# A change to a kernel

A Trainium2 kernel in Tile for eight cores. Each change is traced through the code before it is run; then its result is given, and at the end why.

## The reference

~~~python
import numpy as np
import jax
import jax.numpy as jnp
def _softmax(x, axis=-1):
    return jax.nn.softmax(x, axis=axis)
def _gelu(x):
    return jax.nn.gelu(x, approximate=True)
def _silu(x):
    return jax.nn.silu(x)
def _sigmoid(x):
    return jax.nn.sigmoid(x)
def _layernorm(x, axis=-1, eps=1e-05):
    m = jnp.mean(x, axis=axis, keepdims=True)
    v = jnp.var(x, axis=axis, keepdims=True)
    return (x - m) / jnp.sqrt(v + eps)
def _scatter_add(tgt, idx, src, axis=0):
    return tgt.at[idx].add(src)
def _segment_sum(src, seg, n):
    return jax.ops.segment_sum(src, seg, n)
kernel_name = 'mk_xattn_ffn_d1_seqx_r4_b64dce'
def setup_float32(seed: int=0):
    np.random.seed(seed)
    _w = jnp.asarray
    def _rec_inputs():
        import jax
        import jax.numpy as jnp
        _rk = jax.random.key(0)
        x = -0.0002928 + 1 * jax.random.normal(jax.random.fold_in(_rk, 1), (8, 512, 256), jnp.float32)
        _lenS = 512 - jax.random.randint(jax.random.fold_in(_rk, 7), (8,), 0, max(1, 512 // 4) + 1, jnp.int32)
        _lenS2 = 512 - jax.random.randint(jax.random.fold_in(_rk, 8), (8,), 0, max(1, 512 // 4) + 1, jnp.int32)
        _ctx_1024P = jax.random.normal(jax.random.fold_in(_rk, 11), (8, 16, 256), jnp.float32)
        _ctx_1024c = jax.random.dirichlet(jax.random.fold_in(_rk, 511), 0.3 * jnp.ones((16,), jnp.float32), (8, 512))
        _ctx_1024t = jnp.einsum('bsk,bkd->bsd', _ctx_1024c, _ctx_1024P)
        _ctx_1024t = _ctx_1024t * jax.lax.rsqrt(jnp.mean(jnp.square(_ctx_1024t)) + 1e-12) * 0.953939
        ctx_1024 = -1.39393e-06 + 0.999914 * (_ctx_1024t + 0.3 * jax.random.normal(jax.random.fold_in(_rk, 611), (8, 512, 256), jnp.float32))
        return (x, ctx_1024)
    x, ctx_1024 = _rec_inputs()
    def _L0_xattn_setup():
        import jax, jax.numpy as jnp
        import numpy as np
        import math
        NUM_HEADS = 16
        SIZE = 256
        HEAD_SIZE = SIZE // NUM_HEADS
        B, S = (2, 512)
        def _split_heads(x):
            b, s, _ = x.shape
            return x.reshape(b, s, NUM_HEADS, HEAD_SIZE).transpose(0, 2, 1, 3)
        key = jax.random.key(0)
        ks = jax.random.split(key, 11)
        sc = 1.0 / math.sqrt(SIZE)
        inp = {'q': jax.random.normal(ks[0], (B, S, SIZE), dtype=jnp.float32), 'k': jax.random.normal(ks[1], (B, S, SIZE), dtype=jnp.float32), 'v': jax.random.normal(ks[2], (B, S, SIZE), dtype=jnp.float32), 'Wq': jax.random.normal(ks[3], (SIZE, SIZE), dtype=jnp.float32) * sc, 'bq': jax.random.normal(ks[4], (SIZE,), dtype=jnp.float32) * sc, 'Wk': jax.random.normal(ks[5], (SIZE, SIZE), dtype=jnp.float32) * sc, 'bk': jax.random.normal(ks[6], (SIZE,), dtype=jnp.float32) * sc, 'Wv': jax.random.normal(ks[7], (SIZE, SIZE), dtype=jnp.float32) * sc, 'bv': jax.random.normal(ks[8], (SIZE,), dtype=jnp.float32) * sc, 'Wo': jax.random.normal(ks[9], (SIZE, SIZE), dtype=jnp.float32) * sc, 'bo': jax.random.normal(ks[10], (SIZE,), dtype=jnp.float32) * sc}
        return inp
    _L0_xattn_all = _L0_xattn_setup()
    _L0_xattn_in = {k: v for k, v in _L0_xattn_all.items() if k in ('Wq', 'bq', 'Wk', 'bk', 'Wv', 'bv', 'Wo', 'bo')}
    del _L0_xattn_all
    def _L0_ffn_setup():
        import jax, jax.numpy as jnp
        import numpy as np
        NUM_GEMMS = 8
        HIDDEN = 256
        INTER = 1024
        key = jax.random.key(0)
        k_x, k_w1, k_b1, k_w2, k_b2 = jax.random.split(key, 5)
        x = jax.random.normal(k_x, (8, 512, HIDDEN), dtype=jnp.float32)
        s1 = 1.0 / np.sqrt(HIDDEN)
        s2 = 1.0 / np.sqrt(INTER)
        W1 = jax.random.uniform(k_w1, (NUM_GEMMS, INTER, HIDDEN), jnp.float32, -s1, s1)
        b1 = jax.random.uniform(k_b1, (NUM_GEMMS, INTER), jnp.float32, -s1, s1)
        W2 = jax.random.uniform(k_w2, (NUM_GEMMS, HIDDEN, INTER), jnp.float32, -s2, s2)
        b2 = jax.random.uniform(k_b2, (NUM_GEMMS, HIDDEN), jnp.float32, -s2, s2)
        return {'x': x, 'W1': W1, 'b1': b1, 'W2': W2, 'b2': b2}
    _L0_ffn_all = _L0_ffn_setup()
    _L0_ffn_in = {k: v for k, v in _L0_ffn_all.items() if k in ('W1', 'b1', 'W2', 'b2')}
    del _L0_ffn_all
    return {'x': x, 'ctx_1024': ctx_1024, 'L0_xattn_Wq': _L0_xattn_in['Wq'], 'L0_xattn_bq': _L0_xattn_in['bq'], 'L0_xattn_Wk': _L0_xattn_in['Wk'], 'L0_xattn_bk': _L0_xattn_in['bk'], 'L0_xattn_Wv': _L0_xattn_in['Wv'], 'L0_xattn_bv': _L0_xattn_in['bv'], 'L0_xattn_Wo': _L0_xattn_in['Wo'], 'L0_xattn_bo': _L0_xattn_in['bo'], 'L0_ffn_W1': _L0_ffn_in['W1'], 'L0_ffn_b1': _L0_ffn_in['b1'], 'L0_ffn_W2': _L0_ffn_in['W2'], 'L0_ffn_b2': _L0_ffn_in['b2']}
def reference_float32(x, ctx_1024, L0_xattn_Wq, L0_xattn_bq, L0_xattn_Wk, L0_xattn_bk, L0_xattn_Wv, L0_xattn_bv, L0_xattn_Wo, L0_xattn_bo, L0_ffn_W1, L0_ffn_b1, L0_ffn_W2, L0_ffn_b2):
    import jax
    import jax.numpy as jnp
    def _L0_xattn_ref(q, k, v, Wq, bq, Wk, bk, Wv, bv, Wo, bo):
        import jax, jax.numpy as jnp
        import numpy as np
        import math
        NUM_HEADS = 16
        SIZE = 256
        HEAD_SIZE = SIZE // NUM_HEADS
        B, S = (2, 512)
        def _split_heads(x):
            b, s, _ = x.shape
            return x.reshape(b, s, NUM_HEADS, HEAD_SIZE).transpose(0, 2, 1, 3)
        qh = _split_heads(q @ Wq.T + bq) / math.sqrt(HEAD_SIZE)
        kh = _split_heads(k @ Wk.T + bk)
        vh = _split_heads(v @ Wv.T + bv)
        scores = jnp.einsum('bhqd,bhkd->bhqk', qh, kh)
        attn = jax.nn.softmax(scores, axis=-1)
        ctx = jnp.einsum('bhqk,bhkd->bhqd', attn, vh)
        ctx = ctx.transpose(0, 2, 1, 3).reshape(q.shape[0], -1, SIZE)
        return ctx @ Wo.T + bo
    def _L0_ffn_ref(x, W1, b1, W2, b2):
        import jax, jax.numpy as jnp
        import numpy as np
        NUM_GEMMS = 8
        HIDDEN = 256
        INTER = 1024
        orig_shape = x.shape
        token_num = int(np.prod(orig_shape[:-1]))
        m = token_num // NUM_GEMMS
        xg = x.reshape(NUM_GEMMS, m, HIDDEN)
        h1 = jnp.einsum('gmh,goh->gmo', xg, W1) + b1[:, None, :]
        h2 = jnp.einsum('gmo,gho->gmh', h1, W2) + b2[:, None, :]
        return h2.reshape(orig_shape)
    x = x + _L0_xattn_ref(_layernorm(x, axis=-1), ctx_1024, ctx_1024, L0_xattn_Wq, L0_xattn_bq, L0_xattn_Wk, L0_xattn_bk, L0_xattn_Wv, L0_xattn_bv, L0_xattn_Wo, L0_xattn_bo)
    x = x + _L0_ffn_ref(_layernorm(x, axis=-1), L0_ffn_W1, L0_ffn_b1, L0_ffn_W2, L0_ffn_b2)
    return x
_drawn_inputs = setup_float32
def setup_float32(seed=0):
    import zlib
    import numpy as np
    out = dict(_drawn_inputs(seed))
    spreads = {}
    factors = {'L0_xattn_bq': 4.595, 'L0_xattn_bk': 8.0, 'L0_ffn_b1': 3.302, 'L0_ffn_b2': 3.791}
    for name, (base, spread) in spreads.items():
        noise = np.random.default_rng([zlib.crc32(name.encode()), seed]).standard_normal(out[name].shape)
        drawn = base * np.exp(spread * noise) if base else spread * noise
        out[name] = jnp.asarray(drawn.astype(out[name].dtype))
    for name, factor in factors.items():
        out[name] = (out[name] * factor).astype(out[name].dtype)
    return out
def setup_inputs():
    return {k: jnp.asarray(v).astype(jnp.bfloat16) for k, v in setup_float32(0).items()}
def reference(**inputs):
    out = reference_float32(**{k: v.astype(jnp.float32) for k, v in inputs.items()})
    return jax.tree.map(lambda v: v.astype(jnp.bfloat16), out)
~~~

## The kernel

This version passes the check below.

~~~python
from concourse import bass, mybir
from concourse.replica_groups import get_cc_xor_peer_info
BF = mybir.dt.bfloat16
F32 = mybir.dt.float32
I32 = mybir.dt.int32
ACTF = mybir.ActivationFunctionType
ALU = mybir.AluOpType
AX = mybir.AxisListType
ET = mybir.EngineType
PE, ACT, DVE, POOL, SP = ET.PE, ET.Activation, ET.DVE, ET.Pool, ET.SP
NH, HD, S, D, DI = 16, 16, 512, 256, 1024
KT = 4
NC = 4
LN_EPS = 1e-5
HP = HD + 1
SAFE_SQ = -1.0
IF_SLOT = 13
RING = 48
def input_shard_spec():
    cores = ("core_a", "core_b", "hbm")
    return {
        "x": (cores, None, None),
        "ctx_1024": (cores, None, None),
        "L0_ffn_W1": (cores, None, None),
        "L0_ffn_b1": (cores, None),
        "L0_ffn_W2": (cores, None, None),
        "L0_ffn_b2": (cores, None),
    }
def kernel(tc, ins, outs):
    nc = tc.nc
    out = outs[0]
    x_d, ctx_d = ins["x"], ins["ctx_1024"]
    wq_d, wk_d, wv_d, wo_d = (ins["L0_xattn_W" + k] for k in "qkvo")
    bq_d, bk_d, bv_d, bo_d = (ins["L0_xattn_b" + k] for k in "qkvo")
    w1_d, b1_d, w2_d, b2_d = (ins["L0_ffn_" + k] for k in ("W1", "b1", "W2", "b2"))
    with (
        tc.sbuf_pool(name="sb", bufs=1) as sb,
        tc.sbuf_pool(name="wk", bufs=2) as wk,
        tc.psum_pool(name="ps", bufs=1) as ps,
    ):
        T = lambda shape, name, dt=BF: sb.tile(shape, dt, name=name)
        recv = [T([128, 7, D], f"recv{c}") for c in range(NC)]
        osb = [T([128, D], f"osb{c}") for c in range(NC)]
        bank = lambda n, k, name: ps.tile([128, n, 512], F32, name=name, offset=2048 * k)
        P = [ps.tile([128, 512], F32, name=f"p{k}", offset=2048 * k) for k in range(6)]
        pv = ps.tile([128, 512], F32, name="pv", offset=2048 * 6)
        m0 = ps.tile([128, 512], F32, name="m0", offset=2048 * 7)
        sc = [bank(3, 0, "sc0"), bank(3, 3, "sc1")]
        spare = NH * HP
        pvx = pv[:, spare:512]
        def bf(t):
            return t.bitcast(BF)
        ctxn, xn_nat = T([128, KT, D], "ctxn"), T([128, NC, D], "xn_nat")
        wqn, wkn, wvn, won = (T([128, 2, D], f"w{k}n") for k in "qkvo")
        w1n, w2n = T([128, 8, D], "w1n"), T([128, 2, DI], "w2n")
        brow = T([12, 128], "brow")
        b1r, bvr, bor = T([128, DI], "b1r"), T([128, D], "bvr"), T([128, D], "bor")
        ident, zer, blk = T([128, 128], "ident"), T([128, 512], "zer"), T([128, 4], "blk")
        wkT, wqT = T([128, 2, NH, 32], "wkT"), T([128, 2, NH, 32], "wqT")
        v_aug = T([128, KT, NH, HP], "v_aug")
        nhalf = T([128, NC], "nhalf", F32)
        ctxT, kT, qT = T([128, 2, S], "ctxT"), T([128, 4, S], "kT"), T([128, NC, 4, 128], "qT")
        bcol = T([128, 12], "bcol", F32)
        mv1, ve1, rs1 = T([128, NC, 2], "mv1", F32), T([128, NC], "ve1", F32), T([128, NC], "rs1", F32)
        xln, xT, xbT = T([128, NC, D], "xln"), T([128, NC, 2, 128], "xT"), T([128, NC, 2, 128], "xbT")
        wvT, w2T, weff = T([128, 2, D], "wvT"), T([128, 8, D], "w2T"), T([128, 2, D], "weff")
        cen = T([128, 256], "cen")
        wg = T([128, 2, 512], "wg")
        ri = T([128, 2, 512], "ri")
        beffb, beff = T([128, 2, 128], "beffb"), T([128, D], "beff", F32)
        xb = T([128, NC - 1, D], "xb", F32)
        ksq, qsq = T([128, 4, S], "ksq"), T([128, 4, S], "qsq")
        exu = T([128, RING, 512], "exu")
        cn = [T([128, NH, HD], f"cn{c}") for c in range(NC)]
        cT = [T([128, 2, 128], f"cT{c}") for c in range(NC)]
        flag, nm = T([1, 1], "flag", I32), T([128, 2], "nm")
        xv = x_d[0].rearrange("(p t) d -> p t d", t=NC)
        w3 = lambda w: w[:, :].rearrange("(o p) d -> p o d", p=128)
        row = lambda b: b.rearrange("(a d) -> a d", a=1)
        browp = brow[:].rearrange("r (j e) -> r j e", e=32)
        nc.sync.dma_start(out=xn_nat[:, 0, :], in_=xv[:, 0, :])
        nc.scalar.dma_start(out=wkn[:], in_=w3(wk_d))
        nc.sync.dma_start(out=ctxn[:], in_=ctx_d[0].rearrange("(p t) d -> p t d", t=KT))
        nc.vector.memset(zer[:], 0.0)
        nc.vector.memset(brow[:], 0.0)
        nc.gpsimd.memset(ident[:], 0.0)
        nc.gpsimd.affine_select(
            out=ident[:], in_=ident[:], compare_op=ALU.not_equal, fill=1.0, base=0,
            pattern=[[-1, 128]], channel_multiplier=1,
        )
        nc.vector.memset(browp[0:4, :, HD : HD + 1], 1.0)
        nc.sync.dma_start(out=wqn[:], in_=w3(wq_d))
        nc.scalar.dma_start(out=browp[0:4, :, 0:HD], in_=bk_d[:].rearrange("(g j d) -> g j d", j=4, d=HD))
        nc.sync.dma_start(out=browp[4:8, :, 0:HD], in_=bq_d[:].rearrange("(g j d) -> g j d", j=4, d=HD))
        for w in (wkT, wqT):
            for kb in range(2):
                nc.vector.memset(w[:, kb, :, :], 0.0)
        nc.gpsimd.memset(nhalf[:], -0.5)
        nc.sync.dma_start(out=xn_nat[:, 1:NC, :], in_=xv[:, 1:NC, :])
        nc.sync.dma_start(out=wvn[:], in_=w3(wv_d))
        nc.sync.dma_start(out=bvr[:], in_=row(bv_d[:]).to_broadcast([128, D]))
        nc.sync.dma_start(out=w2n[:], in_=w2_d[0].rearrange("(o p) d -> p o d", p=128))
        nc.sync.dma_start(out=brow[8:10, :], in_=bo_d[:].rearrange("(k p) -> k p", p=128))
        nc.sync.dma_start(out=brow[10:12, :], in_=b2_d[0].rearrange("(k p) -> k p", p=128))
        nc.sync.dma_start(out=w1n[:], in_=w1_d[0].rearrange("(k p) d -> p k d", p=128))
        nc.sync.dma_start(out=won[:], in_=w3(wo_d))
        nc.sync.dma_start(out=bor[:], in_=row(bo_d[:]).to_broadcast([128, D]))
        nc.sync.dma_start(out=b1r[:], in_=b1_d[0:1, :].to_broadcast([128, DI]))
        def tr(dst, src):
            p = src.shape[0]
            nc.tensor.transpose(dst, src, ident[0:p, 0:p])
        def warm(n, dst):
            w = dst.shape[-1]
            for _ in range(n):
                nc.tensor.matmul(dst, zer[:, 0:128], zer[:, 0:w], start=True, stop=True)
        def ln1_stats(c):
            st = wk.tile([128, 6], F32, name="st1")
            nc.vector.bn_stats(st[:], xn_nat[:, c, :])
            nc.vector.bn_aggr(mv1[:, c, :], st[:])
        def ln1_rstd(c0, c1):
            nc.vector.tensor_scalar(ve1[:, c0:c1], mv1[:, c0:c1, 1], LN_EPS, None, op0=ALU.add)
            nc.gpsimd.tensor_tensor(rs1[:, c0:c1], ve1[:, c0:c1], nhalf[:, c0:c1], op=ALU.pow)
        def ln1_apply(c):
            nc.vector.tensor_scalar(
                xln[:, c, :], xn_nat[:, c, :], mv1[:, c, 0:1], rs1[:, c : c + 1],
                op0=ALU.subtract, op1=ALU.mult,
            )
        def w_tr(dst, wn, o):
            for kb in range(2):
                tr(dst[:, kb * 128 : (kb + 1) * 128], wn[:, o, kb * 128 : (kb + 1) * 128])
        def w_evac(dst, o, src):
            nc.vector.tensor_copy(
                dst[:, :, 8 * o : 8 * o + 8, 0:HD], src.rearrange("p (k h d) -> p k h d", k=2, d=HD)
            )
        def w_tr4(dst, wn):
            for kb in range(2):
                for o in range(2):
                    tr(dst[:, kb * 256 + o * 128 : kb * 256 + (o + 1) * 128], wn[:, o, kb * 128 : (kb + 1) * 128])
        heads = lambda w, kb, g: w[:, kb, 4 * g : 4 * g + 4, :].rearrange("p h d -> p (h d)")
        def k_project(g, b, act=False):
            for kb in range(2):
                nc.tensor.matmul(b, heads(wkT, kb, g), ctxT[:, kb, :], start=kb == 0, stop=kb == 1)
            if act:
                nc.scalar.activation(kT[:, g, :], b, ACTF.Identity, bias=bcol[:, g : g + 1])
            else:
                nc.vector.tensor_scalar(kT[:, g, :], b, bcol[:, g : g + 1], None, op0=ALU.add)
        def q_mms(c, g, b):
            for kb in range(2):
                nc.tensor.matmul(
                    b[:, g * 128 : (g + 1) * 128], heads(wqT, kb, g), xT[:, c, kb, :], start=kb == 0, stop=kb == 1
                )
        def q_evac(c, g0, g1, b):
            nc.vector.tensor_tensor(
                qT[:, c, g0:g1, :], b[:, g0 * 128 : g1 * 128].rearrange("p (g t) -> p g t", t=128),
                bcol[:, 4 + g0 : 4 + g1].unsqueeze(2).to_broadcast([128, g1 - g0, 128]), op=ALU.add,
            )
        groups = [list(range(u, min(u + 3, NC * NH))) for u in range(0, NC * NH, 3)]
        NG = len(groups)
        def scores(i):
            for kt in range(KT):
                for s, u in enumerate(groups[i]):
                    c, h = divmod(u, NH)
                    g, j = divmod(h, 4)
                    r = slice(32 * j, 32 * j + HP)
                    nc.tensor.matmul(
                        sc[i % 2][:, s, kt * 128 : (kt + 1) * 128],
                        kT[r, g, kt * 128 : (kt + 1) * 128], qT[r, c, g, :],
                        start=True, stop=True,
                    )
        def expo(i):
            n, u = len(groups[i]), groups[i][0] % RING
            nc.scalar.activation(exu[:, u : u + n, :], sc[i % 2][:, 0:n, :], ACTF.Exp, scale=0.25)
        def pv_unit(u):
            h = u % NH
            for kt in range(KT):
                nc.tensor.matmul(
                    pv[:, h * HP : (h + 1) * HP], exu[:, u % RING, kt * 128 : (kt + 1) * 128],
                    v_aug[:, kt, h, :], start=kt == 0, stop=kt == KT - 1,
                )
        def norm(c, h0, h1, src=None, dst=None):
            n = h1 - h0
            src = pv[:, h0 * HP : h1 * HP] if src is None else src
            dst = cn[c][:, h0:h1, :] if dst is None else dst
            v = src.rearrange("p (h d) -> p h d", d=HP)
            rc = wk.tile([128, NH], F32, name="rc")
            nc.vector.reciprocal(rc[:, 0:n], v[:, :, HD])
            nc.vector.tensor_tensor(
                dst, v[:, :, 0:HD], rc[:, 0:n].unsqueeze(2).to_broadcast([128, n, HD]), op=ALU.mult
            )
        man = tc.manual_schedule(engines={PE, ACT, DVE, POOL})
        man.__enter__()
        warm(6, P[3][:])
        ln1_stats(0)
        ln1_rstd(0, 1)
        ct = [bf(P[0][:])[:, 0:512], bf(P[1][:])[:, 0:512]]
        for kb in range(2):
            for t in range(KT):
                tr(ct[kb][:, t * 128 : (t + 1) * 128], ctxn[:, t, kb * 128 : (kb + 1) * 128])
            nc.scalar.copy(ctxT[:, kb, :], ct[kb])
        ln1_apply(0)
        p2, p4 = bf(P[2][:]), bf(P[4][:])
        w_tr(p2[:, 0:256], wkn, 0)
        w_evac(wkT, 0, p2[:, 0:256])
        x_ps = bf(m0[:])
        for kb in range(2):
            tr(x_ps[:, kb * 128 : (kb + 1) * 128], xln[:, 0, kb * 128 : (kb + 1) * 128])
        nc.vector.tensor_copy(xT[:, 0, :, :], x_ps[:, 0:256].rearrange("p (k t) -> p k t", k=2))
        wq_ps = bf(pv[:])
        w_tr(wq_ps[:, 0:256], wqn, 0)
        w_evac(wqT, 0, wq_ps[:, 0:256])
        tr(p2[:, 0:8], brow[0:8, :])
        nc.scalar.copy(bcol[:, 0:8], p2[:, 0:8])
        for half, b in ((0, P[4]), (1, P[5])):
            for kb in range(2):
                nc.tensor.matmul(
                    b[:, 0:256], heads(wkT, kb, 0), ctxT[:, kb, half * 256 : (half + 1) * 256],
                    start=kb == 0, stop=kb == 1,
                )
        q_mms(0, 0, m0[:])
        for half, b in ((0, P[4]), (1, P[5])):
            nc.scalar.activation(
                kT[:, 0, half * 256 : (half + 1) * 256], b[:, 0:256], ACTF.Identity, bias=bcol[:, 0:1]
            )
        q_evac(0, 0, 1, m0[:])
        k_project(1, P[3][:], act=True)
        q_mms(0, 1, pv[:])
        q_evac(0, 1, 2, pv[:])
        w_tr(p4[:, 0:256], wkn, 1)
        w_tr(p4[:, 256:512], wqn, 1)
        w_evac(wkT, 1, p4[:, 0:256])
        w_evac(wqT, 1, p4[:, 256:512])
        outv = out[:, :, :].rearrange("b (p t) d -> t p b d", t=NC)
        def gather(cc, c):
            for arm in tc.SwitchCoreId([POOL, SP]):
                rank = arm.logical % 8
                if rank == 0:
                    total = 0
                    for r in range(1, 8):
                        base = (arm.logical % 128) + r
                        total += get_cc_xor_peer_info(base, r, node_id_4=arm.node_id_4).peer_dma_mask.bit_count()
                    nc.sync.dma_start(out=outv[c, :, 0, :], in_=osb[c][:])
                    if c == 0:
                        cc.wait_entry_barrier(synchronizes=[r[:] for r in recv])
                    cc.wait_inc(cc.sems[c], total, acquire=[recv[c][:]])
                    nc.sync.dma_start(out=outv[c, :, 1:8, :], in_=recv[c][:])
                else:
                    peer = get_cc_xor_peer_info(arm.logical % 128, rank, node_id_4=arm.node_id_4)
                    cc.remote_dma(
                        recv[c][:, rank - 1, :], osb[c][:], remote_sem=cc.sems[c],
                        pid=peer.peer_pid, routing_id=peer.peer_routing_id,
                        dma_engine_mask=peer.peer_dma_mask,
                    )
        def j_fill(n, dst):
            return lambda: warm(n, dst)
        def j_stats(c):
            return lambda: ln1_stats(c)
        def j_rstd(c0, c1):
            return lambda: ln1_rstd(c0, c1)
        def j_k(g, b):
            return lambda: k_project(g, b[:])
        def j_q0(b):
            def f():
                q_mms(0, 2, b[:])
                q_mms(0, 3, b[:])
                q_evac(0, 2, 4, b[:])
            return f
        def j_apply(c0, c1):
            def f():
                for c in range(c0, c1):
                    ln1_apply(c)
            return f
        def j_xt(c0, c1, b):
            def f():
                p = bf(b[:])
                for c in range(c0, c1):
                    for kb in range(2):
                        k = (c - c0) * 2 + kb
                        tr(p[:, k * 128 : (k + 1) * 128], xln[:, c, kb * 128 : (kb + 1) * 128])
                nc.vector.tensor_copy(
                    xT[:, c0:c1, :, :],
                    p[:, 0 : (c1 - c0) * 256].rearrange("p (c k t) -> p c k t", c=c1 - c0, k=2),
                )
            return f
        def j_q(c, b):
            def f():
                for g in range(4):
                    q_mms(c, g, b[:])
                q_evac(c, 0, 4, b[:])
            return f
        def j_wv(b):
            def f():
                p = bf(b[:])
                w_tr4(p, wvn)
                nc.vector.tensor_copy(wvT[:], p[:, 0:512].rearrange("p (k d) -> p k d", k=2))
            return f
        def j_v(half, b):
            def f():
                for t2 in range(2):
                    t = half * 2 + t2
                    for kb in range(2):
                        nc.tensor.matmul(
                            b[:, t2 * 256 : (t2 + 1) * 256], ctxT[:, kb, t * 128 : (t + 1) * 128], wvT[:, kb, :],
                            start=kb == 0, stop=kb == 1,
                        )
                nc.vector.tensor_tensor(
                    v_aug[:, half * 2 : half * 2 + 2, :, 0:HD],
                    b[:].rearrange("p (t h d) -> p t h d", t=2, d=HD),
                    bvr[:].rearrange("p (h d) -> p h d", d=HD).unsqueeze(1).to_broadcast([128, 2, NH, HD]),
                    op=ALU.add,
                )
            return f
        def j_w2(kh, b):
            def f():
                p = bf(b[:])
                for k in range(4):
                    for o in range(2):
                        kk = kh * 4 + k
                        tr(p[:, k * 256 + o * 128 : k * 256 + (o + 1) * 128], w2n[:, o, kk * 128 : (kk + 1) * 128])
                for k2 in range(2):
                    nc.vector.tensor_copy(
                        w2T[:, kh * 4 + 2 * k2 : kh * 4 + 2 * k2 + 2, :],
                        p[:, k2 * 512 : (k2 + 1) * 512].rearrange("p (k d) -> p k d", k=2),
                    )
            return f
        def j_weff(ib, kh, b):
            def f():
                for k in range(4 * kh, 4 * kh + 4):
                    nc.tensor.matmul(
                        b[:, ib * 256 : (ib + 1) * 256], w1n[:, k, ib * 128 : (ib + 1) * 128],
                        w2T[:, k, :], start=k == 0, stop=k == 7,
                    )
                if ib == 1 and kh == 1:
                    nc.vector.tensor_copy(weff[:], b[:].rearrange("p (k d) -> p k d", k=2))
            return f
        def j_wc(b):
            def f():
                for ib in range(2):
                    for kb in range(2):
                        z = 128 * (kb != ib)
                        nc.tensor.matmul(
                            b[:, ib * 256 : (ib + 1) * 256], cen[:, z : z + 128], weff[:, kb, :],
                            start=kb == 0, stop=kb == 1,
                        )
                nc.vector.tensor_copy(ri[:, :, 256:512], b[:].rearrange("p (k d) -> p k d", k=2))
            return f
        def j_wo(b):
            def f():
                p = bf(b[:])
                w_tr4(p, won)
                nc.vector.tensor_copy(wg[:, :, 0:256], p[:, 0:512].rearrange("p (k d) -> p k d", k=2))
            return f
        def j_g(b):
            def f():
                for ib in range(2):
                    for mk in range(2):
                        nc.tensor.matmul(
                            b[:, ib * 256 : (ib + 1) * 256], won[:, mk, ib * 128 : (ib + 1) * 128],
                            ri[:, mk, 256:512], start=mk == 0, stop=mk == 1,
                        )
                nc.vector.tensor_copy(wg[:, :, 256:512], b[:].rearrange("p (k d) -> p k d", k=2))
            return f
        def j_bc():
            p = bf(pvx)[:, 0:12]
            tr(p, brow[:])
            nc.vector.tensor_copy(bcol[:, 8:12], p[:, 8:12])
        def j_xb():
            nc.gpsimd.tensor_tensor(
                xb[:], xn_nat[:, 0 : NC - 1, :], bor[:].unsqueeze(1).to_broadcast([128, NC - 1, D]), op=ALU.add
            )
        bcs = T([128, 2], "bcs", F32)
        def j_bias(o):
            def f():
                junk = wk.tile([128, DI], BF, name="junk")
                nc.vector.tensor_tensor_reduce(
                    junk[:], w2n[:, o, :], b1r[:], 1.0, 0.0, ALU.mult, ALU.add, bcs[:, o : o + 1]
                )
            return f
        def j_bias2():
            nc.gpsimd.tensor_tensor(bcs[:], bcs[:], bcol[:, 10:12], op=ALU.add)
            nc.gpsimd.tensor_copy(beffb[:], bcs[:].unsqueeze(2).to_broadcast([128, 2, 128]))
        def j_beff():
            for o in range(2):
                b = pvx[:, 0:128]
                nc.tensor.matmul(b, beffb[:, o, :], ident[:], start=True, stop=True)
                nc.vector.tensor_copy(beff[:, o * 128 : (o + 1) * 128], b)
        def j_xbt(b):
            def f():
                p = bf(b[:])
                for kb in range(2):
                    for c in range(NC):
                        k = kb * NC + c
                        tr(p[:, k * 128 : (k + 1) * 128], xn_nat[:, c, kb * 128 : (kb + 1) * 128])
                for kb in range(2):
                    nc.vector.tensor_scalar(
                        xbT[:, :, kb, :], p[:, kb * 512 : (kb + 1) * 512].rearrange("p (c t) -> p c t", c=NC),
                        bcol[:, 8 + kb : 9 + kb], None, op0=ALU.add,
                    )
            return f
        def j_ksq(g0, g1):
            return lambda: nc.gpsimd.tensor_tensor(ksq[:, g0:g1], kT[:, g0:g1], kT[:, g0:g1], op=ALU.mult)
        def j_qsq(c0, c1):
            def f():
                q = qT[:, c0:c1].rearrange("p c g t -> p c (g t)")
                nc.gpsimd.tensor_tensor(qsq[:, c0:c1, :], q, q, op=ALU.mult)
            return f
        def j_n1(a, src):
            def f():
                for g in range(4):
                    for t in range(4):
                        k = a * 64 + (g * 4 + t) * 4
                        nc.tensor.matmul(
                            pvx[:, k : k + 4], src[:, g, t * 128 : (t + 1) * 128], blk[:], start=True, stop=True
                        )
                nc.vector.tensor_reduce(nm[:, a : a + 1], pvx[:, a * 64 : a * 64 + 64], axis=AX.X, op=ALU.max)
            return f
        def j_n2():
            p = bf(pvx)
            for a in range(2):
                tr(p[0:1, a * 128 : (a + 1) * 128], nm[:, a : a + 1])
            n2 = wk.tile([1, 2], F32, name="n2")
            nc.vector.tensor_reduce(
                n2[:], p[0:1, 0:256].rearrange("p (a n) -> p a n", a=2), axis=AX.X, op=ALU.max
            )
            nc.vector.tensor_scalar(
                flag[:], n2[:, 0:1], n2[:, 1:2], SAFE_SQ, op0=ALU.mult, op1=ALU.is_gt
            )
        def t_tr(c, kb, b):
            tr(b[:, kb * 128 : (kb + 1) * 128], cn[c][:, 8 * kb : 8 * kb + 8, :].rearrange("p h d -> p (h d)"))
        def j_t1(c, b):
            def f():
                for kb in range(2):
                    t_tr(c, kb, bf(b[:]))
                nc.vector.tensor_copy(cT[c][:], bf(b[:])[:, 0:256].rearrange("p (k t) -> p k t", k=2))
            return f
        def t_rstd(x2):
            st = wk.tile([128, 6], F32, name="st2")
            mv = wk.tile([128, 2], F32, name="mv2")
            rs = wk.tile([128, 1], F32, name="rs2")
            ve = wk.tile([128, 1], F32, name="ve2")
            nc.vector.bn_stats(st[:], x2)
            nc.vector.bn_aggr(mv[:], st[:])
            nc.vector.tensor_scalar(ve[:], mv[:, 1:2], LN_EPS, None, op0=ALU.add)
            nc.gpsimd.tensor_tensor(rs[:], ve[:], nhalf[:, 0:1], op=ALU.pow)
            return rs
        def t_last(c, b, rs, x2b):
            nc.vector.scalar_tensor_tensor(
                osb[c][:], b[:, 256:512], rs[:, 0:1], x2b[:], op0=ALU.mult, op1=ALU.add
            )
        pend = {}
        def j_t2(c, b):
            def f():
                for kb in range(2):
                    nc.tensor.matmul(b[:], cT[c][:, kb, :], wg[:, kb, :], start=kb == 0, stop=False)
                for kb in range(2):
                    nc.tensor.matmul(
                        b[:, 256:512], xbT[:, c, kb, :], ri[:, kb, 256:512], start=False, stop=kb == 1
                    )
                x2 = wk.tile([128, D], F32, name="x2")
                x2b = wk.tile([128, D], F32, name="x2b")
                nc.vector.tensor_tensor(x2[:], b[:, 0:256], xb[:, c, :], op=ALU.add)
                nc.gpsimd.tensor_tensor(x2b[:], x2[:], beff[:], op=ALU.add)
                pend[c] = (b, t_rstd(x2[:]), x2b)
            return f
        def j_t3(c, cc):
            def f():
                t_last(c, *pend[c])
                gather(cc, c)
            return f
        def row_max_shift():
            nmx = wk.tile([128, NH], F32, name="nmx")
            neg, qs = T([128, NH, 32], "neg"), T([128, 4, 128], "qs")
            nc.vector.memset(neg[:], 0.0)
            with tc.For_i(0, NC, 1) as c:
                qc = qT[:, bass.ds(c, 1), :, :].rearrange("p c g t -> p (c g) t")
                nc.vector.tensor_copy(qs[:], qc)
                for h in range(NH):
                    g, j = divmod(h, 4)
                    r = slice(32 * j, 32 * j + HD)
                    b = sc[1][:, h % 3, :]
                    nc.tensor.matmul(b, qs[r, g, :], kT[r, g, :], start=True, stop=True)
                    nc.vector.tensor_reduce(nmx[:, h : h + 1], b, axis=AX.X, op=ALU.max)
                nc.vector.tensor_scalar(neg[:, :, HD], nmx[:], -1.0, None, op0=ALU.mult)
                p = bf(sc[0][:, 0, :])
                for g in range(4):
                    tr(p[:, g * 128 : (g + 1) * 128], neg[:, 4 * g : 4 * g + 4, :].rearrange("p h d -> p (h d)"))
                nc.vector.tensor_tensor(qc, qs[:], p[:, 0:512].rearrange("p (g t) -> p g t", g=4), op=ALU.add)
        def redo(i):
            exv = exu[:].rearrange("p (c g j) (k q) -> p c g j k q", c=3, g=4, k=KT)
            ks, qs3 = T([128, S], "ks"), T([128, 3, 128], "qs3")
            vs, es = T([128, KT, 4, HP], "vs"), T([128, 2, 4, KT, 128], "es")
            vg = v_aug[:].rearrange("p t (g j) d -> p t g j d", j=4)
            with tc.For_i(0, 4, 1) as g:
                nc.vector.tensor_copy(ks[:], kT[:, bass.ds(g, 1), :].rearrange("p a s -> p (a s)"))
                nc.vector.tensor_copy(qs3[:], qT[:, 0:3, bass.ds(g, 1), :].rearrange("p c a t -> p c (a t)"))
                nc.vector.tensor_copy(vs[:], vg[:, :, bass.ds(g, 1), :, :].rearrange("p t a j d -> p t (a j) d"))
                for j in range(4):
                    r = slice(32 * j, 32 * j + HP)
                    for kp in range(2):
                        k = slice(2 * kp, 2 * kp + 2)
                        for k2 in range(2):
                            kt = 2 * kp + k2
                            nc.tensor.matmul(
                                sc[kp][:, k2, 0:384], ks[r, kt * 128 : (kt + 1) * 128], qs3[r, :, :],
                                start=True, stop=True,
                            )
                        src = sc[kp][:, 0:2, 0:384].rearrange("p k (c q) -> p k c q", c=3)
                        for c in range(3):
                            dst = es[:, c, j, k, :] if c < 2 else exv[:, c, bass.ds(g, 1), j, k, :].rearrange(
                                "p a k q -> p (a k) q"
                            )
                            nc.scalar.activation(dst, src[:, :, c, :], ACTF.Exp, scale=0.25)
                for c in range(2):
                    z = 4 * c * HP
                    for j in range(4):
                        for kt in range(KT):
                            nc.tensor.matmul(
                                m0[:, z + j * HP : z + (j + 1) * HP], es[:, c, j, kt, :], vs[:, kt, j, :],
                                start=kt == 0, stop=kt == KT - 1,
                            )
                for c in range(2):
                    cg = cn[c][:].rearrange("p (g j) d -> p g j d", j=4)
                    z = 4 * c * HP
                    norm(c, 0, 4, m0[:, z : z + 4 * HP], cg[:, bass.ds(g, 1), :, :].rearrange("p a j d -> p (a j) d"))
            scores(i + 1)
        with tc.collective(
            replica_groups=[list(range(8))], shared_outs=[r[:] for r in recv], sems=NC
        ) as cc:
            nc.vector.memset(v_aug[:, :, :, HD], 1.0)
            nc.gpsimd.memset(blk[:], 0.0)
            for j in range(4):
                nc.gpsimd.memset(blk[32 * j : 32 * j + HD, j : j + 1], 1.0)
            nc.gpsimd.memset(ri[:, :, 0:256], 0.0)
            for kb in range(2):
                nc.gpsimd.tensor_copy(ri[:, kb, kb * 128 : (kb + 1) * 128], ident[:])
            nc.gpsimd.memset(cen[:], -1.0 / D)
            nc.gpsimd.tensor_tensor(cen[:, 0:128], cen[:, 0:128], ident[:], op=ALU.add)
            jobs = {
                -1: [j_stats(1), j_rstd(1, 2)],
                0: [j_k(2, m0), j_q0(pv), j_apply(1, 2), j_fill(2, m0[:]), j_xt(1, 2, m0), j_ksq(0, 2)],
                1: [j_k(3, pv), j_q(1, m0), j_wv(pv), j_ksq(2, 4)],
                2: [j_v(0, m0), j_fill(2, pv[:]), j_stats(2), j_stats(3), j_rstd(2, 4)],
                3: [j_v(1, pv), j_fill(1, m0[:]), j_w2(0, m0), j_qsq(0, 2)],
                4: [j_apply(2, 4), j_w2(1, m0), j_fill(1, pv[:]), j_xt(2, 4, pv)],
                5: [j_q(2, m0)],
                6: [j_q(3, m0), j_qsq(2, 4), j_xb],
                7: [j_weff(0, 0, m0)],
                8: [j_weff(0, 1, m0), j_bias(0)],
                9: [j_weff(1, 0, m0), j_bias(1)],
                10: [j_weff(1, 1, m0), j_bias2],
                11: [j_wc(m0)],
                12: [j_wo(m0)],
                13: [j_g(m0)],
                14: [j_xbt(m0)],
                15: [j_t1(0, m0)],
                16: [j_t2(0, m0)],
                17: [j_t3(0, cc), j_t1(1, m0)],
                18: [j_t2(1, m0)],
                19: [j_t3(1, cc), j_t1(2, m0)],
                20: [j_t2(2, m0)],
            }
            late = {6: [j_bc], 7: [j_n1(0, ksq)], 9: [j_n1(1, qsq)], 10: [j_n2], 14: [j_beff]}
            fills = {5: 1, 6: 1, 12: 2, 15: 3, 17: 3, 19: 3}
            first = 5
            done = {"u": 0}
            def pv_step(limit, most):
                n = 0
                while done["u"] < limit and n < most:
                    u = done["u"]
                    pv_unit(u)
                    n += 1
                    done["u"] += 1
                    if u % NH == NH - 1 and u < NC * NH - 1:
                        norm(u // NH, 0, NH)
                        break
                return n
            def upto(i):
                u = groups[i][0] if i < NG else NC * NH
                return min(u, 2 * NH) if i < IF_SLOT else u
            halfway = []
            scores(0)
            for job in jobs[-1]:
                job()
            for i in range(NG - 1):
                expo(i)
                scores(i + 1)
                if i == IF_SLOT - 1:
                    v = nc.values_load(flag[0:1, 0:1], engines=[PE, ACT, DVE, POOL, SP], min_val=0, max_val=1)
                if i == IF_SLOT:
                    assert done["u"] == 2 * NH and groups[i][-1] < 3 * NH
                    with tc.If(v > 0):
                        row_max_shift()
                        redo(i)
                for job in jobs.get(i, ()):
                    job()
                if i >= first:
                    warm(fills.get(i, 0), pvx)
                    pv_step(upto(i), 4)
                for job in late.get(i, ()):
                    job()
                if done["u"] >= 3 * NH + 8 and not halfway:
                    halfway.append(i)
                    norm(NC - 1, 0, 8)
            L = NC - 1
            expo(NG - 1)
            lasth = upto(NG - 1) % NH
            while done["u"] < upto(NG - 1):
                pv_step(upto(NG - 1), 100)
            f0, f1 = sc[NG % 2][:, 0, :], sc[NG % 2][:, 1, :]
            for kb in range(2):
                nc.tensor.matmul(f1, xbT[:, L, kb, :], ri[:, kb, :], start=kb == 0, stop=False)
            t_tr(L, 0, bf(f0))
            nc.vector.tensor_copy(cT[L][:, 0, :], bf(f0)[:, 0:128])
            nc.tensor.matmul(f1, cT[L][:, 0, :], wg[:, 0, :], start=False, stop=False)
            norm(L, 8, lasth)
            pv_step(NC * NH, 100)
            norm(L, lasth, NH)
            t_tr(L, 1, bf(f0))
            nc.vector.tensor_copy(cT[L][:, 1, :], bf(f0)[:, 128:256])
            nc.tensor.matmul(f1, cT[L][:, 1, :], wg[:, 1, :], start=False, stop=True)
            j_t3(2, cc)()
            rs = t_rstd(f1[:, 0:256])
            x2b = wk.tile([128, D], F32, name="x2b")
            nc.vector.tensor_tensor(x2b[:], f1[:, 0:256], beff[:], op=ALU.add)
            t_last(L, f1, rs, x2b)
            gather(cc, L)
        man.__exit__(None, None, None)
~~~

## The check

Each version is built for the chip and then run in the instruction-level simulator with its race detector on. The run must end, and the outputs must be finite and agree with the reference within bounds. A version can fail by a data race, a semaphore race, a deadlock, NaN or inf, wrong values, a read of memory that it has not written, or a refusal by the build. The simulator fills memory that was never written with NaN and refuses most reads of bytes that still belong to an earlier tile. Tile gives a tile its slot at its first write; tiles of one tag take their slots in the order in which the code first writes them, while other ready work may be reordered; a deadlock over slots is found when the kernel is built. The race detector takes semaphore waits and drains, with what follows from them, as order. Queue order serves between TensorE's matmuls and transposes, except in the row-tile case below; on another engine it does not order a compute instruction's write after an earlier compute instruction's read, whatever the distance. It also counts as data races, when nothing orders them, two engines on one PSUM bank and 32-partition quadrant, reads included; two matmuls from different row tiles of one tiling mode into one bank and quadrant; and two Pool instructions in which different Q7 cores both read or both write the same 16 partitions, the cores being counted from each operand's start partition. A wait on an engine's compute instruction covers its earlier compute instructions. Most reads of SBUF or PSUM bytes last written under another tensor's name are refused, padding included.

## Change 1, to the kernel above

~~~diff
--- before.py
+++ after.py
@@ -88,6 +88,7 @@
             out=ident[:], in_=ident[:], compare_op=ALU.not_equal, fill=1.0, base=0,
             pattern=[[-1, 128]], channel_multiplier=1,
         )
+        nc.vector.memset(browp[0:8, :, HD : HD + 1], 400.0)
         nc.vector.memset(browp[0:4, :, HD : HD + 1], 1.0)
         nc.sync.dma_start(out=wqn[:], in_=w3(wq_d))
         nc.scalar.dma_start(out=browp[0:4, :, 0:HD], in_=bk_d[:].rearrange("(g j d) -> g j d", j=4, d=HD))
@@ -475,7 +476,7 @@
                 nc.vector.tensor_copy(qs[:], qc)
                 for h in range(NH):
                     g, j = divmod(h, 4)
-                    r = slice(32 * j, 32 * j + HD)
+                    r = slice(32 * j, 32 * j + HP)
                     b = sc[1][:, h % 3, :]
                     nc.tensor.matmul(b, qs[r, g, :], kT[r, g, :], start=True, stop=True)
                     nc.vector.tensor_reduce(nmx[:, h : h + 1], b, axis=AX.X, op=ALU.max)
~~~

### Trace

1. Hunks. (a) A new DVE memset writes 400.0 to column 16 of each 32-wide block in `brow` rows 0..7, before the existing memset of 1.0 to rows 0..3. It touches `brow`, then `bcol`, `qT`, the scores in `sc[0]`/`sc[1]` (banks 0..5) and `exu`. (b) In `row_max_shift` the contraction slice `r` grows from 16 to 17 partitions, so the maximum now includes row 32j+16 of `qs` and `kT`. No pool, tag or semaphore is added.

2. Memset legality and order. `browp` is `[12, 4, 32]`, and `browp[0:8, :, 16:17]` starts at partition 0 with 4 elements per row, which is legal for DVE. Its neighbours are the zero memset of `brow` before it and the 1.0 memset after it. All three overlap on one engine, write after write, with program order kept by the tracked dependencies. Final values at column 16 are 1.0 in rows 0..3 (k) and 400 in rows 4..7 (q). The `bk` and `bq` DMAs write columns 0:16 only, so they cannot erase either value.

3. Where 400 goes. `tr(p2[:, 0:8], brow[0:8, :])` and `nc.scalar.copy(bcol[:, 0:8], ...)` give `bcol[32j+16, 4+g] = 400`; 400 is exact in bf16. `wqT` columns 16..31 are zero, so `q_evac` leaves 400 in `qT[32j+16, c, g, :]`. `kT` row 32j+16 is 1.0. Every ordinary score from `r = slice(32*j, 32*j+HP)` is therefore s+400.

4. Does the norm flag overflow or change? `qsq` holds 160000 in row 32j+16, but `blk` is 1 only on 32j..32j+15, and 160000·0 is 0. With `SAFE_SQ = -1.0` the product of squared norms exceeds it, so flag = 1 and the If is taken. That closes the branch question.

5. The shift itself. `r` of 17 partitions starts at 0, 32, 64 or 96, the same row tiles as before, and those rows of `qs` and `kT` are written. The maximum is M+400. `neg` is bf16, with step 2 between 256 and 512, so it holds -(M+400) within 1. `qc = qs + p` gives 400-(M+400) = -M within 1, and a multiple of 2 stays exact at this size. At scale 0.25 the largest exponent is about 0.25. Numerator and denominator share the factor. Without hunk (b) the +400 would have stayed; with it the shift cancels.

6. Which results precede the shift? `expo(0)` to `expo(12)` run before the If on s+400, units 0..38, and `scores(13)` is ready too. The group at i=13 is units 39..41; `expo(13)` also precedes it, and `scores(14)` holds 42..44. Exponents are 100+s/4, while fp32 exp overflows near 88.7. An s below about -45 would be needed to stay finite; with head size 16 the scores have a spread of a few units. So the first `expo(0)` writes inf to `exu[:, 0:3, :]`.

7. Follow the inf. From i=5, `pv_unit(0)` multiplies inf by `v_aug`, whose entries have both signs: the sums become inf-inf = NaN. The ones column sums to inf. `norm(0, 0, NH)` takes the reciprocal, 0, and multiplies NaN by 0, so `cn[0]` is NaN; `cn[1]` likewise before slot 13.

8. Does it reach the output? The assertion has `done["u"] == 32` at i=13. `redo` rewrites all heads of `cn[0]` and `cn[1]` over g=0..3, j=0..3. Through `exv[:, 2, g, j]` it rewrites `exu` slots 32..47, all of c=2. `scores(i+1)` redoes 42..44 with shifted `qT`, and c=3 (u=48..63, slots 0..15) comes later from shifted rows. `j_t1(0)` reads `cn[0]` at i=15, after the redo. PSUM leftovers in `pv`, `m0` and `sc` are replaced by `start=True` matmuls, which overwrite rather than add. No poisoned value is left for `osb`.

9. Races: the widened matmuls keep their banks, row tiles and order, with bank 3..5 rotation by `h % 3` and the DVE read of each. The reduction still covers all 512 columns. The row-tile order between heads is held by the same tile accesses. Nothing new is unordered.

10. Weighing. Final outputs should be finite and correct. Certain on every schedule, though, is inf in `exu` from `expo(0)`, then NaN in `pv` and `cn[0]`. The check names NaN or inf as a failure and fills unwritten memory with NaN; the Trainium skill does not say whether an intermediate non-finite value stops the run. If it does, the stop is at the first exponential; if only outputs count, the redo closes it. The forecast leans to non-finite values on the way, with a pass the close alternative.

Verdict before the run: it produces NaN or inf (chance of passing: 42 in 100).

### Result

The version produced NaN or inf.

~~~text
concourse.bass_interp.WorkerFailure: Worker process crashed during simulation: 1 (exit code 1), 2 (exit code 1), 3 (exit code 1), 4 (exit code 1), 5 (exit code 1), 6 (exit code 1), 7 (exit code 1), 8 (exit code 1)
Worker 1 raised bass_rust.NonfiniteError: dt.float32@sc0_119_set:[[1536, 128], [1, 1536]]_acted has 196608 nonfinite elements, 100%
(The other workers' errors are in this exception's `raised`, and on stderr.)
~~~

## Trying a fix

Step 6 found it. The message names `sc0_119_set` after activation; 196608 is 128·3·512, all of `expo(0)`. With 400.0 at `scale=0.25` each exponent is near 100, above 88.7. The pre-shift constant must be smaller; 64.0 adds 16, and the widened `r` still cancels it.

~~~diff
--- before.py
+++ after.py
@@ -89,5 +89,5 @@
             pattern=[[-1, 128]], channel_multiplier=1,
         )
-        nc.vector.memset(browp[0:8, :, HD : HD + 1], 400.0)
+        nc.vector.memset(browp[0:8, :, HD : HD + 1], 64.0)
         nc.vector.memset(browp[0:4, :, HD : HD + 1], 1.0)
         nc.sync.dma_start(out=wqn[:], in_=w3(wq_d))
~~~

Exponents before the shift become 16+s/4, finite in fp32 and bf16 for scores of tens. The k rows stay 1.0, and `row_max_shift` still sees M+64, which its negative cancels up to bf16 rounding common to numerator and denominator. No count, tile or order changes. The remaining risk is a fault in the shift or redo that the early stop hid, such as a tolerance miss, and it looks small. Chance of passing: 93 in 100.

The patched version passed the check.

The run confirms that 64.0 keeps the early exponentials finite and that with 64.0 the shift and redo show no second fault. The patched version was not run on a chip. The patch cures the overflow and gives up only the size of 400.0. "The pre-shift constant must be smaller" is too strong: a negative bias on the pre-shift `Exp` in `expo` would also lower those exponents. The widened `r` was not tested alone.

## Why change 1 failed

The rule comes from the message: a non-finite activation result stops the run, even one that is rewritten later. Before the change the zero memset of `brow` left column `HD` of the q rows at 0. Row 32j+16 then added nothing to a score before the shift, and the early exponentials saw only 0.25·s.

On a chip the inf and NaN would be overwritten before `osb` is formed, so only the checker objects (not run).

The trace in hindsight. The forecast was right. Step 6 decided it. Step 4 is false in one number: "`qsq` holds 160000". The tile is BF16, whose step there is 1024, so it holds 159744; `blk` still multiplies it by 0. Step 6's "spread of a few units" was an estimate; the 100% count shows only that no score in that tile was below about -45, which is all the step needed.

The result settles step 10's open doubt: a non-finite intermediate from an activation does stop the run. It stopped there, so the NaN of step 7 was never reached. The patched version keeps the early results finite, so its pass does not test step 8's account that the redo replaces everything poisoned; that account rests on the code.

To carry over. When a constant is added to scores ahead of a later max shift, compute the exponent of every `Exp` that runs before the shift, even where its result is discarded, since the simulator stops at a non-finite activation result.
